# A change to a kernel

A Trainium2 kernel in raw Bass. Each change is traced through the code before it is run; then its result is given, and at the end why.

## The inputs

From the reference program:

~~~python
kernel_name = 'mk_gps_d1_gnn_r8_44b1e4'
~~~

The reference program's inputs, by name, type and shape:

~~~text
x: float32 [1250, 512]
src: int32 [40000]
dst: int32 [40000]
edge_attr_20: float32 [40000, 20]
edge_attr_3: float32 [40000, 3]
edge_weight: float32 [40000]
L0_gnn_W_in2f_s: float32 [128, 128]
L0_gnn_W_in2f_v: float32 [128, 128]
L0_gnn_Wf1: float32 [20, 128]
L0_gnn_bf1: float32 [128]
L0_gnn_Wf2: float32 [128, 768]
L0_gnn_bf2: float32 [768]
L0_gnn_W1_s: float32 [256, 128]
L0_gnn_W1_v: float32 [256, 128]
L0_gnn_W2_s: float32 [128, 128]
L0_gnn_W2_v: float32 [128, 128]
L0_mix_Wq: float32 [512, 512]
L0_mix_Wk: float32 [512, 512]
L0_mix_Wv: float32 [512, 512]
L0_mix_Wo: float32 [512, 512]
L0_mix_bo: float32 [512]
L0_ffn_Ins_tk: float32 [1, 16, 512]
L0_ffn_gate_w: float32 [512, 8]
L0_ffn_expert_w: float32 [8, 512, 512]
L0_ffn_expert_b: float32 [8, 512]
L0_ffn_gamma_w: float32 [8, 512]
L0_ffn_beta_w: float32 [8, 512, 512]
L0_ffn_rmod_w: float32 [512, 8]
~~~

## The kernel

This version passes the check below. Parts that the changes do not touch are left out, as marked.

~~~python
from contextlib import ExitStack
import numpy as np
import concourse.bass as bass
from concourse import mybir
F32 = mybir.dt.float32
F32R = mybir.dt.float32r
BF16 = mybir.dt.bfloat16
I32 = mybir.dt.int32
ALU = mybir.AluOpType
ACT = mybir.ActivationFunctionType
AX_X = mybir.AxisListType.X
ds = bass.ds
# ... lines 13 to 55 left out
def gps_layer(nc, x, src, dst, edge_attr_20, edge_attr_3, edge_weight, W_in2f_s, W_in2f_v, Wf1, bf1, Wf2, bf2,
              W1_s, W1_v, W2_s, W2_v, Wq, Wk, Wv, Wo, bo, Ins_tk, gate_w, expert_w, expert_b, gamma_w, beta_w,
              rmod_w, out):
    N, D = x.shape
# ... lines 60 to 62 left out
    NB = 10
    NT = N // NB
# ... lines 65 to 89 left out
    ROW = D + 2
# ... lines 91 to 97 left out
    with ctx:
        def sb(name, shape, dt=F32):
            return ctx.enter_context(nc.sbuf_tensor(name, shape, dt))
        def sem(name):
            return ctx.enter_context(nc.semaphore(name))
        def sems(name, n):
            return [sem(f"{name}{k}") for k in range(n)]
        PS = ctx.enter_context(nc.psum_tensor("PS", [P, 8, 512], F32))
        X = sb("X", [P, NB, D])
# ... lines 107 to 120 left out
        rstd = small[:, 36:46]
        stats = small[:, 48:108].rearrange("p (t s) -> p t s", s=6)
        aggr = small[:, 108:128].rearrange("p (t s) -> p t s", s=2)
# ... lines 124 to 325 left out
        XF = c4(NB * ROW).rearrange("p (t n) -> p t n", t=NB)
# ... lines 327 to 431 left out
        tab_psum, tab_ready, tab_out = sem("table_psum"), sem("table_ready"), sems("table_out", 2)
        q_psum, k_psum, v_psum = sem("q_psum"), sem("k_psum"), sem("v_psum")
        q_shift, k_shift, q_exp, k_exp = sem("q_shifted"), sem("k_shifted"), sem("q_exp"), sem("k_exp")
        q_norm, k_norm, v_ready = sem("q_normal"), sem("k_normal"), sem("v_ready")
        qT_psum, qT_ready = sem("qT_psum"), sem("qT_ready")
        counts_ready, counts_psum = sem("counts_ready"), sem("counts_psum")
        counts_read, places_ready = sem("counts_read"), sem("spare_places_ready")
        edge_places = sem("edge_places_ready")
        spare_bases = sem("spare_bases_ready")
        runs_ready = sem("run_tables_ready")
        moments, squares = sem("row_means"), sem("row_squares")
        empty_ready, empty_scattered = sem("empty_record_ready"), sem("empty_scattered")
        ctx_psum, ctx_ready = sem("context_psum"), sem("context_added")
        mo_psum, mo_ready = sem("context_wo_psum"), sem("context_wo_ready")
        y_psum, mix_added = sem("mix_psum"), sem("mix_added")
        mi_psum, z_ready = sem("ins_mean_psum"), sem("router_parts_ready")
        router_mix_psum, router_mix_read = sem("router_and_mix_psum"), sem("router_and_mix_read")
        beta_in, beta_used, beta_psum = sems("beta_in", BSL), sem("beta_used"), sem("beta_psum")
        router_ready = sem("router_ready")
        staged, f_staged = sem("edge_columns_staged"), sem("f_staged")
        f_used = sem("f_transposed")
        f_high = sem("f_high_staged")
        fT_ready, z_psum, h_ready = sem("fT_ready"), sem("z_psum"), sem("h_ready")
        log_stage = sem("log_stage")
        hh_ready, hl_ready = sem("h_high_ready"), sem("h_low_ready")
        wf2_l = sem("wf2_low_ready")
        w_psum, w_act, w_dve = sem("filter_psum"), sem("filter_by_act"), sem("filter_by_dve")
        b2_psum, b2_ready = sem("b2_psum"), sem("b2_rows_ready")
        scattered = sems("step_scattered", RING)
        indirect_turn = sem("indirect_turn")
        rec_in = sems("record_in", RBS)
        gathered = sems("quad_gathered", GBS)
        acc_zero = sem("sums_zeroed")
        g_ready, pc_ready = sem("filtered_scalar_ready"), sem("direction_products_ready")
        dot_sum, b_ready = sem("dot_sum"), sem("message_b")
        onehot, d_ready = sem("onehot_ready"), sem("message_d")
        summed, flushed = sem("tile_summed"), sem("group_added")
        we_in = [(wqkv_in[0], 32), (wqkv_in[1], 32), (wqkv_in[2], 32), (wsv_in, 32), (wo_in, 16), (bo_in, 16),
                 (ffn_small_in, 64), (w12_in, 16 * 5)]
        we_split_h, we_split_l = sem("expert_w_high_ready"), sem("expert_w_low_ready")
        aT_psum, aT_ready = sem("sumsT_psum"), sem("sumsT_ready")
        sv_psum, s_abs, s_ln, s_ready = sem("mixed_psum"), sem("s_abs"), sem("s_log"), sem("s_ready")
# ... lines 474 to 480 stand in the diff
        tables = sem("row_tables_filled")
        dispatched = sem("tokens_dispatched")
        total_psum, slots_ready = sem("expert_totals_psum"), sem("slots_ready")
        blank_ready, token_ready = sem("blank_rows_ready"), sem("slot_tokens_ready")
        shift_ready, prob_exp = sem("logits_shifted"), sem("logits_exp")
        comb_ready, combT_psum, combT_ready = sem("combine_ready"), sem("combineT_psum"), sem("combineT_ready")
        bias_psum, bias_added = sem("expert_bias_psum"), sem("expert_bias_added")
        def slot_in(n):
            k = n % XGS
            if n < X8:
                return rec_in[k], all_records(k) + 16 * (n // XGS + 1)
            return gathered[k], all_gathers(k) + 16 * len(range(X8 + k, n + 1, XGS))
        xg_psum, xs_ready = sem("slot_rowsT_psum"), sem("slot_rowsT_ready")
        xl_ready = sem("slot_rowsT_low_ready")
        eo_psum, yb_ready = sem("expert_psum"), sem("expert_rows_ready")
        y_out = [(scattered[k], landed(k)) for k in range(YBS)]
        assert YBS == RING and X8 % XGS == 0
        yg_in = [(beta_in[k], 16 * len([e for e in range(X8) if beta_slot(e) == k])) for k in range(BSL)]
        yg_in += [(s, 32) for s in x_in]
        yg_in += [(rec_in[k], all_records(k)) for k in range(XGS, RBS)]
        yg_in += [(f_in[k], 16 * (len(range(k, CHUNKS, 2)) + (k == (CHUNKS - 1) % 2))) for k in range(2)]
        YGS = len(yg_in)
        def rows_landed(n):
            return [(y_out[k][0], y_out[k][1] + 16 * len(range(k, n, YBS))) for k in range(YBS)]
        def token_rows(t):
            return YE if t < EARLY_TILES else YG[:, t, :]
        final = sem("token_rows_added")
        o_out = sem("output_stored")
        block = ctx.enter_context(nc.Block())
        row_parts = (slice(0, NT // 16 * 16), slice(NT // 16 * 16, NT))
        quads = [(t, min(4, NB - t)) for t in range(0, NB, 4)]
        batches = [(0, 3), (3, 3), (6, 2), (8, 1), (9, 1)]
        PLACED = [t0 + n + 1 for t0, n in batches]
        place_bank = [4 * (t % 2) + 1 for t in PLACED]
        total_bank = 7
        NODE_STEPS = PLACED[-1] + 1
        logit_bank, logit_at = 7, KD * NT
        assert logit_at + X8 <= 512
        COUNT_TILE = 5
        TILE_STEP, PER = 3, 6
        CTX_STEP = TILE_STEP + PER * NB - 1
        WO_STEP = CTX_STEP + 2
        BETA_PER = 2
        early = 4
        beta_step = [CTX_STEP - PER * (early - n) for n in range(early)]
        beta_step += list(range(CTX_STEP, CTX_STEP + X8 * KD // BETA_PER - early))
# ... lines 527 to 549 left out
        def _(sp):
            xv = x.rearrange("(t p) d -> p t d", p=NT)
            def load_x(ts, s):
                for rows in row_parts:
                    sp.dma_start(X[rows, ts, :], xv[rows, ts, :]).then_inc(s, 16)
# ... lines 555 to 636 left out
            for q in range(GROUPS):
# ... lines 638 to 645 left out
                t0 = 0
                for run, at, n in SCHEDULE[q]:
# ... lines 648 to 650 left out
                    sp.dma_start(record_slot(q)[:, t0:t0 + n].rearrange("p t r -> p (t r)"), rows)\
                        .then_inc(rec_in[q % RBS], 16)
                    t0 += n
# ... lines 654 to 686 left out
            for t in range(NB):
                sp.wait_ge(final, 2 * (t + 1))
                sp.wait_ge(bias_added, t + 1)
                for rows in row_parts:
                    sp.dma_start(out[t * NT:(t + 1) * NT, :][rows, :], X[rows, t, :]).then_inc(o_out, 16)
# ... lines 692 to 695 left out
        def _(pool):
            steps = [0]
            def step(ins):
                steps[0] += 1
                ins.then_inc(pool_step, 1)
                pool.wait_ge(pool_step, steps[0])
# ... lines 702 to 746 left out
            step(g.tensor_tensor(wf1_is_low, wf1_marks[:, 0:1], wf1_marks[:, 1:2], ALU.subtract))
# ... lines 748 to 776 left out
            g.tensor_tensor(b2f, b2f, b2scr, ALU.subtract).then_inc(w_ordered, 1)
# ... lines 778 to 795 left out
            def spare_places():
                pool.wait_ge(spare_bases, 1)
                step(g.tensor_tensor(passed, kd.unsqueeze(2).to_broadcast([P, SPARE, NB]),
                                     cpad.unsqueeze(1).to_broadcast([P, SPARE, NB]), ALU.subtract))
# ... lines 800 to 802 left out
                step(g.tensor_tensor(passed[:, :, 0:2], passed[:, :, 0:2], passed[:, :, 2:4], ALU.add))
                step(g.tensor_tensor(passed[:, :, 0:2], passed[:, :, 0:2], passed[:, :, 8:10], ALU.add))
                step(g.tensor_tensor(pd, passed[:, :, 0], passed[:, :, 1], ALU.add))
                step(g.tensor_tensor(pd, pd, kd, ALU.add))
                step(g.tensor_copy(posi[REM:P, FULL:RC1], pd[REM:P, 0:1]))
                g.tensor_copy(posi[:, RC1:NCOL], pd[:, 1:SPARE]).then_inc(places_ready, 1)
                pool.wait_ge(places_ready, 1)
            spare_places()
            pool.wait_ge(empty_ready, 1)
            for n in range(NCOL - LOOPED):
                spare_record(LOOPED + n)
            pool.wait_ge(edge_places, 2)
            for m in range(STEPS):
                scatter(m // RING, m % RING)
            for q in range(GROUPS):
                pool.wait_ge(rec_in[q % RBS], records(q))
                if q >= GBS:
                    pool.wait_ge(pc_ready, tiles(q - GBS + 1))
                    pool.wait_ge(summed, tiles(q - GBS + 1))
                if q == LATE_GATHERS:
                    pool.wait_ge(y_psum, NB)
                pool.sem_inc(indirect_turn, 1)
                for t in range(tiles_in(q)):
                    idx = record_slot(q)[:, t, 4 * C + 4:4 * C + 5].bitcast(I32)
                    g.indirect_dma_start(out=GB[q % GBS][:, t, 1:5, :].rearrange("p k n -> p (k n)"), out_offset=None,
                                         in_=tab_dram, in_offset=bass.IndirectOffsetOnAxis(ap=idx, axis=0))\
                        .then_inc(gathered[q % GBS], 16)
            def fill_tables():
                for k in range(2):
                    g.iota(xrow[:, k, :], pattern=[[P - NT, NB]], base=X8 * REGION + k * NB * (P - NT) - NT,
                           channel_multiplier=1)
                g.iota(own0, pattern=[[P, X8]], base=0, channel_multiplier=0, allow_small_or_imprecise_dtypes=True)
                g.iota(region0, pattern=[[REGION, X8]], base=0, channel_multiplier=0,
                       allow_small_or_imprecise_dtypes=True)
                g.iota(slot_no, pattern=[[1, MORE]], base=0, channel_multiplier=0,
                       allow_small_or_imprecise_dtypes=True)
                g.iota(slot_pos, pattern=[[0, MORE]], base=P, channel_multiplier=1,
                       allow_small_or_imprecise_dtypes=True)
                g.iota(blank_of, pattern=[[0, -(-MORE // BLANKS)], [P, BLANKS]], base=BLANK_ROWS, channel_multiplier=1,
                       allow_small_or_imprecise_dtypes=True)
                g.iota(round_no, pattern=[[1, ROUNDS]], base=1, channel_multiplier=0,
                       allow_small_or_imprecise_dtypes=True)
# ... lines 845 to 853 stand in the diff
                                         in_=XF[:, t, :], in_offset=None).then_inc(dispatched, 16)
# ... lines 855 to 862 stand in the diff
                pool.wait_ge(xg_psum, n - XGS + 1)
                pool.wait_ge(token_ready, n - XGS + 1)
                g.indirect_dma_start(out=XG[:, n % XGS, :], out_offset=None, in_=xs_dram,
                                     in_offset=bass.IndirectOffsetOnAxis(ap=slot_row[:, n - X8:n - X8 + 1], axis=0))\
                    .then_inc(slot_in(n)[0], 16)
            def scatter_slot(n):
                pool.wait_ge(token_ready, n + 1)
                pool.wait_ge(yb_ready, n + 1)
                place = bass.IndirectOffsetOnAxis(ap=token_row[:, n:n + 1], axis=0)
                g.indirect_dma_start(out=ys_dram, out_offset=place, in_=YB[:, n % YBS, :], in_offset=None)\
                    .then_inc(y_out[n % YBS][0], 16)
            for n in range(SLOTS):
                scatter_slot(n)
                if X8 <= n + XGS + 1 < SLOTS:
                    gather_slot(n + XGS + 1)
        @block.scalar
        def _(act):
            a = nc.scalar
            def std_of(ts, part):
                act.wait_ge(var_ready, part + 1)
                a.activation(rstd[0:NT, ts], var_eps[0:NT, ts], ACT.Sqrt).then_inc(std_ready, 1)
            def moments_of(ts):
                for t in ts:
                    if t > 2:
                        act.wait_ge(moments, t - 2)
                    a.activation(b2_rows[0:NT, :], X[0:NT, t, :], ACT.Copy, scale=-1.0 / D,
                                 accum_out=mean[0:NT, t:t + 1]).then_inc(moments, 1)
                for t in ts:
                    act.wait_ge(moments, t - 1)
                    if t > 2:
                        act.wait_ge(squares, t - 2)
                    a.activation(bb[0:NT, :], X[0:NT, t, :], ACT.Square, bias=mean[0:NT, t:t + 1],
                                 accum_out=var_eps[0:NT, t:t + 1]).then_inc(squares, 1)
            def later_std(ts, last):
                act.wait_ge(squares, last - 1)
                a.activation(rstd[0:NT, ts], var_eps[0:NT, ts], ACT.Sqrt, bias=eps_col[0:NT, :], scale=1.0 / D)\
                    .then_inc(std_ready, 1)
            def evac_xT(t):
                act.wait_ge(xT_psum, t + 1)
                a.activation(XTQ[:, t, :, :].rearrange("p k n -> p (k n)"), PS[:, t % 2, 0:KD * NT], ACT.Copy)\
                    .then_inc(xT_ready, 1)
            def table_rows(t):
# ... lines 905 to 1051 left out
            def evac_sums(t):
                act.wait_ge(aT_psum, t + 1)
                if t >= 2:
                    act.wait_ge(sv_psum, t - 1)
                for b in range(2):
                    last = a.activation(AT[:, t % 2, 4 * b:4 * b + 4, 0:NT],
                                        PS[:, 4 * (t % 2) + b, 0:4 * NT].rearrange("p (k n) -> p k n", n=NT), ACT.Copy)
                last.then_inc(aT_ready, 1)
            def ssp_part(t):
                h = t % 2
                act.wait_ge(sv_psum, t + 1)
                if t >= 2:
                    act.wait_ge(s_ready, t - 1)
                a.activation(sz[:, h, 0:NT], PS[:, 4 * h + 2, 0:NT], ACT.Abs).then_inc(s_abs, 1)
                act.wait_ge(s_abs, 2 * t + 1)
                a.activation(sz[:, h, 0:NT], sz[:, h, 0:NT], ACT.Exp, scale=-1.0).then_inc(s_abs, 1)
                act.wait_ge(s_abs, 2 * t + 2)
                a.activation(sz[:, h, 0:NT], sz[:, h, 0:NT], ACT.Ln, bias=half[:, 0:1], scale=0.5).then_inc(s_ln, 1)
            def inverse_std(t):
                act.wait_ge(var2_ready, t + 1)
                r, w, v = rstd[0:NT, t:t + 1], newton[0:NT, t:t + 1], var_eps[0:NT, t:t + 1]
                a.activation(r, v, ACT.Ln).then_inc(std2_step, 1)
                act.wait_ge(std2_step, 5 * t + 1)
                a.activation(r, r, ACT.Exp, scale=-0.5).then_inc(std2_step, 1)
                act.wait_ge(std2_step, 5 * t + 2)
                a.activation(w, r, ACT.Copy, scale=r).then_inc(std2_step, 1)
                act.wait_ge(std2_step, 5 * t + 3)
                a.activation(w, w, ACT.Copy, scale=v).then_inc(std2_step, 1)
                act.wait_ge(std2_step, 5 * t + 4)
                a.activation(w, w, ACT.Copy, scale=-0.5, bias=1.5).then_inc(std2_step, 1)
                act.wait_ge(std2_step, 5 * t + 5)
                a.activation(r, r, ACT.Copy, scale=w).then_inc(rstd2_ready, 1)
            def split_high(e):
                act.wait_ge(we_in[e][0], we_in[e][1] + 16)
                part = slice(e * KD * OUT, (e + 1) * KD * OUT)
                a.activation(we_high[:, part], WR[:, part], ACT.Copy).then_inc(we_split_h, 1)
            def copy_xT(t):
                act.wait_ge(xfT_psum, t + 1)
                if t >= 2:
                    act.wait_ge(logit_psum, t - 1)
                a.activation(xT[:, t % 2, :, :], PS[:, 7, 0:KD * NT].rearrange("p (k n) -> p k n", k=KD), ACT.Copy)\
                    .then_inc(xT_copied, 1)
# ... lines 1094 to 1108 stand in the diff
                act.wait_ge(xg_psum, n + 1)
                if n >= 2:
                    act.wait_ge(eo_psum, n - 1)
                a.activation(xs_high[:, n % 2, :, :].rearrange("p k n -> p (k n)"), PS[:, n % 2, :], ACT.Copy)\
                    .then_inc(xs_ready, 1)
            def slot_result(n):
                act.wait_ge(eo_psum, n + 1)
                if n >= YBS:
                    act.wait_ge(y_out[n % YBS][0], y_out[n % YBS][1] + 16 * (n // YBS))
                a.activation(YB[:, n % YBS, :], PS[:, 2 + n % 2, :], ACT.Copy).then_inc(yb_ready, 1)
            slot_columns(0)
            for n in range(SLOTS):
                if n + 1 < SLOTS:
                    slot_columns(n + 1)
                slot_result(n)
                if n == SHIFT_SLOT:
                    act.wait_ge(shift_ready, 1)
                    a.activation(prob[0:NT], prob[0:NT], ACT.Exp).then_inc(prob_exp, 1)
                if n == COMB_SLOT:
                    for q, (t0, m) in enumerate(quads):
                        act.wait_ge(combT_psum, q + 1)
                        a.activation(comb_t[0:X8, t0:t0 + m, :],
                                     PS[0:X8, 4 + q, 0:m * NT].rearrange("p (t n) -> p t n", t=m),
                                     ACT.Copy).then_inc(combT_ready, 1)
        @block.vector
        def _(dve):
            v = nc.vector
            steps = [0]
            def step(ins):
                steps[0] += 1
                ins.then_inc(dve_step, 1)
                dve.wait_ge(dve_step, steps[0])
            def statistics(ts, part):
                dve.wait_ge(x_in[part], 32)
                for t in ts:
                    last = v.bn_stats(stats[0:NT, t, :], X[0:NT, t, :])
                step(last)
                for t in ts:
                    last = v.bn_aggr(aggr[0:NT, t, :], stats[0:NT, t, :])
                step(last)
                cols = slice(ts[0], ts[-1] + 1)
                v.tensor_scalar(var_eps[0:NT, cols], aggr[0:NT, cols, 1], EPS, None, ALU.add).then_inc(var_ready, 1)
                step(v.tensor_copy(mean[0:NT, cols], aggr[0:NT, cols, 0]))
            def inverse_root(ts, part):
                cols = slice(ts[0], ts[-1] + 1)
                dve.wait_ge(std_ready, part + 1)
                step(v.reciprocal(rstd[0:NT, cols], rstd[0:NT, cols]))
            def normal(t):
                if t >= XNS:
                    dve.wait_ge(xT_psum, t - XNS + 1)
                v.tensor_scalar(XN[0:NT, t % XNS, :], X[0:NT, t, :], mean[0:NT, t:t + 1], rstd[0:NT, t:t + 1],
                                ALU.subtract if t < 2 else ALU.add, ALU.mult).then_inc(xn_ready, 1)
# ... lines 1161 to 1181 left out
            def block_bases():
# ... lines 1183 to 1191 left out
                step(v.tensor_tensor(ustart, ustart, ntile, ALU.subtract))
# ... lines 1193 to 1196 left out
                step(v.tensor_tensor(cpad, first, filled, ALU.subtract))
# ... lines 1198 to 1203 left out
            def run_level(z):
# ... lines 1205 to 1212 left out
                step(v.tensor_tensor(begun, ends[:, z, :], parts, ALU.subtract))
# ... lines 1214 to 1216 left out
                step(v.tensor_tensor(parts, ends[:, z, :], begun, ALU.subtract))
                v.scalar_tensor_tensor(cursor, parts, size, cursor, ALU.mult, ALU.add)
                step(v.scalar_tensor_tensor(rest, parts, -size, rest, ALU.mult, ALU.add))
            def run_tables():
                every = [P, LEVELS, MAXRUNS, NB]
                v.tensor_tensor(shifts, places_of[:, :, 1:NB + 1], places_of[:, :, 0:NB], ALU.subtract)
# ... lines 1223 to 1233 left out
            def shift(bank, dst, mx, psum_ready, t, signal):
# ... lines 1235 to 1239 left out
                v.tensor_tensor(dst.rearrange("p (h d) -> p h d", h=HEADS), src3,
                                mx[0:NT, :].unsqueeze(2).to_broadcast([NT, HEADS, DH]), ALU.subtract)\
# ... lines 1242 to 1249 left out
            def stage_f_low(i, c):
# ... lines 1251 to 1253 left out
                v.tensor_tensor(feature_columns(m)[:, :, LOW_HIGH:BIAS_HIGH], Fe[:, m // CHUNK % 2, first:first + STEP, :],
                                feature_columns(m)[:, :, HIGH_HIGH:LOW_HIGH].bitcast(F32), ALU.subtract)\
# ... lines 1256 to 1291 left out
            v.tensor_tensor(wf2_low[:, :, :], wf2[:, :, :], wf2_high[:, :, :].bitcast(F32), ALU.subtract)\
# ... lines 1293 to 1314 left out
            def low(i, c):
# ... lines 1316 to 1320 left out
                v.tensor_tensor(h_low[:, h, :], hT[:, h, :], h_high[:, h, :].bitcast(F32), ALU.subtract)\
# ... lines 1322 to 1364 left out
            def add_mix(n):
                dve.wait_ge(y_psum, n + 1)
                v.tensor_tensor(X[0:NT, n, :], X[0:NT, n, :], PS[0:NT, 6 + n % 2, :], ALU.add)\
# ... lines 1368 to 1521 left out
                    for c in range(RING):
                        dve.wait_ge(scattered[c], landed(c))
                    dve.wait_ge(empty_scattered, 16 * (NCOL - LOOPED))
                    dve.wait_ge(acc_zero, ZERO_PARTS)
                    scalar_parts(0)
                    for t in range(TPQ):
                        onehot_of(0, t)
                elif n == 7:
                    scalar_parts(1)
                elif n == 8:
                    messages(0)
                    for t in range(TPQ):
                        onehot_of(1, t)
            scalar_parts(2)
            messages(1)
            for t in range(TPQ):
                onehot_of(2, t)
            assert not any(FLUSHED_IN[:3])
            for q in range(3, FLUSH_END):
                new, old = q < GROUPS, q <= GROUPS
                if new:
                    scalar_parts(q)
                    onehot_of(q, 0)
                if old:
                    dot_first(q - 1)
                if old:
                    dot_second(q - 1)
                if new:
                    onehot_of(q, 1)
                if old:
                    message_d(q - 1)
                if new:
                    onehot_of(q, 2)
                if old:
                    message_b(q - 1)
                if new:
                    onehot_of(q, 3)
                for r in FLUSHED_IN[q]:
                    flush(r, LAST_GROUP[r])
            def activate(t):
                dve.wait_ge(s_ln, t + 1)
                if t >= 2:
# ... lines 1564 to 1584 stand in the diff
                    .then_inc(logit_read, 1)
                dve.wait_ge(logit_read, t + 1)
                step(v.scalar_tensor_tensor(lg[0:NT, t, :], raw_logits[0:NT, :], rstd[0:NT, t:t + 1], rgam[0:NT, :],
                                            ALU.mult, ALU.add))
            def choose(b):
                t0, n = batches[b]
                ts = slice(t0, t0 + n)
                mine = lg[0:NT, ts, :].unsqueeze(3).to_broadcast([NT, n, X8, X8])
                others = lg[0:NT, ts, :].unsqueeze(2).to_broadcast([NT, n, X8, X8])
                more, same = cmp_a[0:NT, 0:n], cmp_b[0:NT, 0:n]
                v.tensor_tensor(more, others, mine, ALU.is_gt)
                step(v.tensor_tensor(same, others, mine, ALU.is_equal))
                step(v.tensor_tensor(same, same, tie[0:NT].unsqueeze(1).to_broadcast([NT, n, X8, X8]), ALU.mult))
                step(v.tensor_tensor(more, more, same, ALU.add))
                step(v.reduce_sum(rank[0:NT, ts, :], more, AX_X))
                step(v.tensor_scalar(sel[0:NT, ts, :], rank[0:NT, ts, :], 2.0, None, ALU.is_lt))
                if b == 0:
                    dve.wait_ge(tables, 1)
                for t in range(t0, t0 + n):
                    last = v.tensor_tensor(cum[0:NT, t + 1, :], cum[0:NT, t, :], sel[0:NT, t, :], ALU.add)
                    if t + 1 < t0 + n:
                        step(last)
                last.then_inc(sel_ready, 1)
                for k in range(2):
                    last = v.tensor_scalar(pick[0:NT, k, ts, :], rank[0:NT, ts, :], float(1 - k), None, ALU.is_equal)
                step(last)
                step(v.tensor_tensor(picked[0:NT, 1, ts, :], pick[0:NT, 1, ts, :],
                                     own0[0:NT, :].unsqueeze(1).to_broadcast([NT, n, X8]), ALU.mult))
                step(v.reduce_sum(XF[0:NT, ts, D + 1], picked[0:NT, 1, ts, :], AX_X))
            def rows_of(dest, ts, n):
                both = picked[0:NT, :, ts, :]
                step(v.tensor_tensor(both, pick[0:NT, :, ts, :],
                                     place[0:NT, ts, :].unsqueeze(1).to_broadcast([NT, 2, n, X8]), ALU.mult))
                step(v.reduce_sum(rowf[0:NT, :, ts], both, AX_X))
                return v.tensor_copy(dest[0:NT, :, ts], rowf[0:NT, :, ts])
            def places(b):
                t0, n = batches[b]
                ts = slice(t0, t0 + n)
                dve.wait_ge(place_psum, b + 1)
                step(v.tensor_tensor(place[0:NT, ts, :],
                                     PS[0:NT, place_bank[b], 0:n * X8].rearrange("p (t e) -> p t e", t=n),
                                     region0[0:NT, :].unsqueeze(1).to_broadcast([NT, n, X8]), ALU.add))
                rows_of(xrow, ts, n).then_inc(rows_ready, 1)
            def slot_tables():
# ... lines 1629 to 1655 left out
                v.tensor_tensor(slot_blank, slot_blank, slot_a, ALU.subtract)
# ... lines 1657 to 1659 left out
            def shifted_logits():
                step(v.reduce_max(st1[0:NT, :], lg[0:NT], AX_X))
                v.tensor_tensor(prob[0:NT], lg[0:NT], st1[0:NT, :].unsqueeze(2).to_broadcast([NT, NB, X8]), ALU.subtract)\
                    .then_inc(shift_ready, 1)
            def mixture():
                over_e = st1[0:NT, :].unsqueeze(2).to_broadcast([NT, NB, X8])
                dve.wait_ge(prob_exp, 1)
                step(v.reduce_sum(st1[0:NT, :], prob[0:NT], AX_X))
                step(v.reciprocal(st1[0:NT, :], st1[0:NT, :]))
                step(v.tensor_tensor(prob[0:NT], prob[0:NT], over_e, ALU.mult))
                v.tensor_tensor(comb[0:NT], prob[0:NT], sel[0:NT], ALU.mult).then_inc(comb_ready, 1)
                step(v.tensor_tensor(prob[0:NT], prob[0:NT], gam8[0:NT, :].unsqueeze(1).to_broadcast([NT, NB, X8]),
                                     ALU.mult))
                step(v.tensor_tensor(picked[0:NT], pick[0:NT],
                                     prob[0:NT].unsqueeze(1).to_broadcast([NT, 2, NB, X8]), ALU.mult))
                step(v.reduce_sum(cgk[0:NT], picked[0:NT], AX_X))
            def split_low(e):
                dve.wait_ge(we_split_h, e + 1)
                part = slice(e * KD * OUT, (e + 1) * KD * OUT)
                v.tensor_tensor(we_low[:, part], WR[:, part], we_high[:, part].bitcast(F32), ALU.subtract)\
                    .then_inc(we_split_l, 1)
            def slot_low(n):
                dve.wait_ge(xs_ready, n + 1)
                if n >= 2:
                    dve.wait_ge(eo_psum, n - 1)
                v.tensor_tensor(xs_low[:, n % 2, :, :].rearrange("p k n -> p (k n)"), PS[:, n % 2, :],
                                xs_high[:, n % 2, :, :].rearrange("p k n -> p (k n)").bitcast(F32), ALU.subtract)\
                    .then_inc(xl_ready, 1)
            def slot_tokens(n):
                own = float(P * n) if n < X8 else slot_own[:, n - X8:n - X8 + 1]
                dve.wait_ge(*slot_in(n))
                v.scalar_tensor_tensor(token_row[:, n:n + 1], XG[:, n % XGS, D + 1:D + 2], own, XG[:, n % XGS, D:D + 1],
                                       ALU.is_equal, ALU.add).then_inc(token_ready, 1)
            def add_bias(t):
                dve.wait_ge(bias_psum, t + 1)
                if t < EARLY_ADDED:
                    dve.wait_ge(final, 2 * t + 2)
                v.tensor_tensor(X[0:NT, t, :], X[0:NT, t, :], PS[0:NT, 4 + t % 4, :], ALU.add).then_inc(bias_added, 1)
            def add_rows(t):
                dve.wait_ge(yg_in[t % YGS][0], yg_in[t % YGS][1] + 32 * (t // YGS + 1))
                if t >= EARLY_ADDED:
                    dve.wait_ge(bias_added, t + 1)
                for k in range(2):
                    if k:
# ... lines 1704 to 1717 stand in the diff
                        places(b)
                for b in range(len(batches)):
                    if t == PLACED[b] - 1:
                        choose(b)
            slot_tables()
            split_low(0)
            for n in range(SLOTS):
                slot_low(n)
                slot_tokens(n)
                if n + 1 < X8:
                    split_low(n + 1)
                elif n == SHIFT_SLOT - 1:
                    shifted_logits()
                elif n == SHIFT_SLOT + 2:
                    mixture()
                elif n in ADD_SLOTS:
                    add_rows(ADD_SLOTS.index(n))
            for t in range(EARLY_ADDED, NB):
                for b in range(NB):
                    if max(EARLY_ADDED, b - BIAS_LEAD) == t:
                        add_bias(b)
                add_rows(t)
        @block.tensor
        def _(pe):
            te = nc.tensor
            idn = ident[0:NT, 0:NT]
            pe.wait_ge(consts, 1)
            def transpose_x(t):
                pe.wait_ge(xn_ready, t + 1)
                if t >= 2:
                    pe.wait_ge(xT_ready, t - 1)
                for k in range(KD):
                    src_ap = XN[0:NT, t % XNS, 0:C] if k == 0 else XN[0:NT, t % XNS, C + k - 1:D:3]
                    last = te.transpose(PS[:, t % 2, k * NT:(k + 1) * NT], src_ap, idn)
                last.then_inc(xT_psum, 1)
            transpose_x(0)
            transpose_x(1)
            def table_product(t):
                pe.wait_ge(xT_ready, t + 1)
                if t == 0:
                    pe.wait_ge(wsv_in, 32)
                else:
# ... lines 1760 to 1997 left out
            def first_mixing(t):
                h, bank = t % 2, 4 * (t % 2) + 2
                pe.wait_ge(aT_ready, t + 1)
                if t >= 2:
                    pe.wait_ge(s_ready, t - 1)
                    pe.wait_ge(x1_ready, t - 1)
                for k in range(2):
                    te.matmul(PS[:, bank, 0:NT], w1s[:, k, :], AT[:, h, 7 * k, 0:NT], start=(k == 0), stop=(k == 1))
                for i in range(3):
                    for k in range(2):
                        last = te.matmul(PS[0:NT, bank, (1 + i) * C:(2 + i) * C], AT[:, h, 4 - 3 * k + i, 0:NT],
                                         w1v[:, k, :], start=(k == 0), stop=(k == 1))
                last.then_inc(sv_psum, 1)
            def second_mixing(t):
                pe.wait_ge(s_ready, t + 1)
                if t:
                    pe.wait_ge(x1_ready, t)
                te.matmul(PS[0:NT, 3, 0:C], S1[:, t % 2, 0:NT], w2s[:, :], start=True, stop=True).then_inc(g_psum, 1)
            def transpose_x1(t):
                pe.wait_ge(x1_ready, t + 1)
                if t:
                    pe.wait_ge(xT_copied, t)
                    pe.wait_ge(logit_read, t)
                for k in range(KD):
                    last = te.transpose(PS[:, 7, k * NT:(k + 1) * NT], X[0:NT, t, k * P:(k + 1) * P], idn)
                last.then_inc(xfT_psum, 1)
            def router_logits(t):
                pe.wait_ge(xT_copied, t + 1)
                for k in range(KD):
                    last = te.matmul(PS[0:NT, logit_bank, logit_at:logit_at + X8], xT[:, t % 2, k, :], gate[:, k, :],
                                     start=(k == 0), stop=(k == KD - 1))
                last.then_inc(logit_psum, 1)
            def earlier_choices(b):
                t0, n = batches[b]
                pe.wait_ge(sel_ready, b + 1)
                pe.wait_ge(aT_ready, min(PLACED[b] + 3, NB))
                if b:
                    pe.wait_ge(rows_ready, b)
                chosen, passed = [x[0:NT, t0:t0 + n, :].rearrange("p t e -> p (t e)") for x in (sel, cum)]
                te.matmul(PS[0:NT, place_bank[b], 0:n * X8], ltri[0:NT, 0:NT], chosen, start=True, stop=False)
                te.matmul(PS[0:NT, place_bank[b], 0:n * X8], ones[0:NT, 0:NT], passed, start=False, stop=True)\
                    .then_inc(place_psum, 1)
                if b == len(batches) - 1:
                    pe.wait_ge(xT_copied, NB)
                    pe.wait_ge(logit_read, NB)
                    te.matmul(PS[:, total_bank, 0:X8], ones[0:NT, 0:P], cum[0:NT, NB, :], start=True, stop=True)\
                        .then_inc(total_psum, 1)
            pe.wait_ge(flushed, RUNS)
            transpose_sums(0)
# ... lines 2047 to 2062 stand in the diff
            def slot_transposes(n):
                pe.wait_ge(*slot_in(n))
                if n >= 2:
                    pe.wait_ge(xl_ready, n - 1)
                for k in range(KD):
                    last = te.transpose(PS[:, n % 2, k * P:(k + 1) * P], XG[:, n % XGS, k * P:(k + 1) * P], ident[:, :])
                last.then_inc(xg_psum, 1)
            def slot_product(n):
                if n < X8:
                    word = n * KD * OUT
                    pe.wait_ge(we_split_h, n + 1)
                else:
                    pe.wait_ge(slots_ready, 1)
                    word = pe.value_load(slot_word[0:1, n - X8:n - X8 + 1], min_val=0, max_val=(X8 - 1) * KD * OUT)
                wh, wl = [w[:, ds(word, KD * OUT)].rearrange("p (k n) -> p k n", k=KD) for w in (we_high, we_low)]
                if n >= 2:
                    pe.wait_ge(yb_ready, n - 1)
                terms = [(xs_high, wh, k) for k in range(KD)] + [(xs_high, wl, k) for k in range(KD)]
                terms += [(xs_low, wh, k) for k in range(KD)]
                for j, (x, w, k) in enumerate(terms):
                    if j == 0:
                        pe.wait_ge(xs_ready, n + 1)
                    elif j == KD and n < X8:
                        pe.wait_ge(we_split_l, n + 1)
                    elif j == 2 * KD:
                        pe.wait_ge(xl_ready, n + 1)
                    last = te.matmul(PS[:, 2 + n % 2, :], x[:, n % 2, k, :], w[:, k, :], start=(j == 0),
                                     stop=(j == len(terms) - 1))
                last.then_inc(eo_psum, 1)
            slot_transposes(0)
            for n in range(SLOTS):
                if n + 1 < SLOTS:
                    slot_transposes(n + 1)
                slot_product(n)
                if n == COMB_SLOT:
                    pe.wait_ge(comb_ready, 1)
                    for u in range(NB):
                        last = te.transpose(PS[0:X8, 4 + u // 4, (u % 4) * NT:(u % 4 + 1) * NT], comb[0:NT, u, :], idn)
                        if u % 4 == 3 or u == NB - 1:
                            last.then_inc(combT_psum, 1)
            pe.wait_ge(combT_ready, 3)
            for t in range(NB):
# ... lines 2105 to 2125 left out
~~~

## The check

Each version is built for the chip and then run in the instruction-level simulator with its race detector on. The run must end, and the outputs must be finite and agree with the reference within bounds. A version can fail by a data race, a semaphore race, a deadlock, NaN or inf, wrong values, a read of memory that it has not written, or a refusal by the build. The simulator fills memory that was never written with NaN and refuses most reads of bytes that still belong to an earlier tile. The race detector takes semaphore waits and drains, with what follows from them, as order. Queue order serves between TensorE's matmuls and transposes, except in the row-tile case below; on another engine it does not order a compute instruction's write after an earlier compute instruction's read, whatever the distance. It also counts as data races, when nothing orders them, two engines on one PSUM bank and 32-partition quadrant, reads included; two matmuls from different row tiles of one tiling mode into one bank and quadrant; and two Pool instructions in which different Q7 cores both read or both write the same 16 partitions, the cores being counted from each operand's start partition. A wait on an engine's compute instruction covers its earlier compute instructions. Most reads of SBUF or PSUM bytes last written under another tensor's name are refused, padding included.

## Change 1, to the kernel above

~~~diff
--- before.py
+++ after.py
@@ -474,7 +474,7 @@
         g_psum, x1_ready = sem("gnn_psum"), sem("x1_ready")
         var2_ready, std2_step = sem("var2_ready"), sem("inverse_root_step")
         rstd2_ready = sem("rstd2_ready")
-        xf_ready, xfT_psum = sem("xf_ready"), sem("xfT_psum")
+        xfT_psum = sem("xfT_psum")
         xT_copied = sem("xT_copied")
         logit_psum, logit_read = sem("logit_psum"), sem("logit_read")
         sel_ready, place_psum, rows_ready = sem("choice_ready"), sem("place_psum"), sem("rows_ready")
@@ -845,9 +845,12 @@
                 g.iota(XF[:, :, D], pattern=[[2 * P, NB]], base=0, channel_multiplier=2,
                        allow_small_or_imprecise_dtypes=True)
                 g.memset(cum[0:NT, 0, :], 0.0).then_inc(tables, 1)
+            def normal2(t):
+                pool.wait_ge(rstd2_ready, t + 1)
+                step(g.tensor_scalar(XF[0:NT, t, 0:D], X[0:NT, t, :], aggr[0:NT, t, 0:1], rstd[0:NT, t:t + 1],
+                                     ALU.subtract, ALU.mult))
             def dispatch(t):
                 pool.wait_ge(rows_ready, [b for b, (t0, n) in enumerate(batches) if t0 <= t < t0 + n][0] + 1)
-                pool.wait_ge(xf_ready, t + 1)
                 for k in range(2):
                     g.indirect_dma_start(out=xs_dram,
                                          out_offset=bass.IndirectOffsetOnAxis(ap=xrow[:, k, t:t + 1], axis=0),
@@ -855,8 +858,12 @@
             pool.wait_ge(rstd2_ready, 1)
             fill_tables()
             pool.wait_ge(regions_blank, 16 * (2 * X8 + BLANKS))
-            for t in range(NB):
-                dispatch(t)
+            early = [range(t0, t0 + n) for t0, n in batches[:-2]] + [range(batches[-2][0], NB)]
+            for ts in early:
+                for t in ts:
+                    normal2(t)
+                for t in ts:
+                    dispatch(t)
             pool.wait_ge(dispatched, 16 * 2 * NB)
             pool.wait_ge(slots_ready, 1)
             def gather_slot(n):
@@ -1094,15 +1101,15 @@
             act.wait_ge(summed, NCOL)
             evac_sums(0)
             evac_sums(1)
-            ssp_part(0)
             for t in range(NB + 1):
+                if t < NB:
+                    ssp_part(t)
+                if t >= 1:
+                    copy_xT(t - 1)
                 if t + 2 < NB:
                     evac_sums(t + 2)
-                if t >= 1:
-                    inverse_std(t - 1)
-                    copy_xT(t - 1)
-                if t + 1 < NB:
-                    ssp_part(t + 1)
+                if t < NB:
+                    inverse_std(t)
             for e in range(X8):
                 split_high(e)
             def slot_columns(n):
@@ -1564,21 +1571,19 @@
                     dve.wait_ge(g_psum, t - 1)
                 v.scalar_tensor_tensor(S1[:, t % 2, 0:NT], PS[:, 4 * (t % 2) + 2, 0:NT], 0.0, sz[:, t % 2, 0:NT],
                                        ALU.max, ALU.add).then_inc(s_ready, 1)
-            def add_gnn(t):
+            def add_vectors(t):
                 xi = X[0:NT, t, C:D].rearrange("p (c i) -> p c i", i=3)
                 dve.wait_ge(sv_psum, t + 1)
                 v.tensor_tensor(xi, xi, PS[0:NT, 4 * (t % 2) + 2, C:D].rearrange("p (i c) -> p c i", i=3), ALU.add)
+            def add_scalars(t):
                 dve.wait_ge(g_psum, t + 1)
                 v.tensor_tensor(X[0:NT, t, 0:C], X[0:NT, t, 0:C], PS[0:NT, 3, 0:C], ALU.add).then_inc(x1_ready, 1)
                 dve.wait_ge(x1_ready, t + 1)
                 step(v.bn_stats(stats[0:NT, t, :], X[0:NT, t, :]))
                 step(v.bn_aggr(aggr[0:NT, t, :], stats[0:NT, t, :]))
                 v.tensor_scalar(var_eps[0:NT, t:t + 1], aggr[0:NT, t, 1:2], EPS, None, ALU.add).then_inc(var2_ready, 1)
-            def normal2(t):
+            def read_logits(t):
                 dve.wait_ge(rstd2_ready, t + 1)
-                v.tensor_scalar(XF[0:NT, t, 0:D], X[0:NT, t, :], aggr[0:NT, t, 0:1], rstd[0:NT, t:t + 1], ALU.subtract,
-                                ALU.mult).then_inc(xf_ready, 1)
-            def read_logits(t):
                 dve.wait_ge(logit_psum, t + 1)
                 v.scalar_tensor_tensor(raw_logits[0:NT, :], gate_sum[0:NT, :], aggr[0:NT, t, 0:1],
                                        PS[0:NT, logit_bank, logit_at:logit_at + X8], ALU.mult, ALU.add)\
@@ -1704,14 +1709,13 @@
                         dve.wait_ge(final, 2 * t + 1)
                     v.scalar_tensor_tensor(X[0:NT, t, :], token_rows(t)[0:NT, k * D:(k + 1) * D], cgk[0:NT, k, t:t + 1], X[0:NT, t, :],
                                            ALU.mult, ALU.add).then_inc(final, 1)
-            activate(0)
             for t in range(NODE_STEPS):
                 if t < NB:
-                    add_gnn(t)
-                if t + 1 < NB:
-                    activate(t + 1)
+                    add_vectors(t)
+                if t < NB:
+                    activate(t)
+                    add_scalars(t)
                 if 1 <= t < NB + 1:
-                    normal2(t - 1)
                     read_logits(t - 1)
                 for b in range(len(batches)):
                     if t == PLACED[b]:
@@ -2047,16 +2051,16 @@
             transpose_sums(1)
             first_mixing(0)
             for t in range(NODE_STEPS):
+                if 1 <= t < NB + 1:
+                    transpose_x1(t - 1)
                 if t + 2 < NB:
                     transpose_sums(t + 2)
-                if t + 1 < NB:
-                    first_mixing(t + 1)
-                if 1 <= t < NB + 1:
-                    transpose_x1(t - 1)
                 if t < NB:
                     second_mixing(t)
                 if 1 <= t < NB + 1:
                     router_logits(t - 1)
+                if t + 1 < NB:
+                    first_mixing(t + 1)
                 for b in range(len(batches)):
                     if t == PLACED[b]:
                         earlier_choices(b)
~~~

### Trace

1. Hunks in order.
   - Semaphore `xf_ready` is removed and `xfT_psum` stays.
   - Pool gains `normal2(t)`, which reads X, aggr and rstd and writes XF. `dispatch` loses its `xf_ready` wait. Pool now runs tiles in groups.
   - The ACT loop becomes `ssp_part(t)`, `copy_xT(t-1)`, `evac_sums(t+2)`, `inverse_std(t)`.
   - DVE `add_gnn` is split into `add_vectors` (PSUM bank 4*(t%2)+2) and `add_scalars` (bank 3). `normal2` leaves DVE, and `read_logits` takes over its `rstd2_ready` wait.
   - The DVE loop becomes `add_vectors(t)`, `activate(t)`, `add_scalars(t)`, `read_logits(t-1)`.
   - The PE loop moves `transpose_x1(t-1)` to the front and `first_mixing(t+1)` behind `router_logits(t-1)`.

2. Removed semaphore. Its printed users were the DVE `then_inc(xf_ready, 1)` and the Pool `wait_ge(xf_ready, t + 1)`, and both go. The order from XF write to dispatch is now `step(g.tensor_scalar(...))`, which waits on `pool_step` before the DMA is issued. Column D comes from the earlier iota on Pool. Column D+1 comes from the DVE `reduce_sum` in `choose`, which precedes the `rows_ready` increment in `places`. Dispatch is fully fed for rows 0:NT.

3. Pool operands. X, aggr and rstd are used as SBUF tiles and XF is too, so no PSUM operand appears. The two pointer scalars are `[NT,1]` and of one dtype. All start at partition 0, so each Q7 core keeps its own 16 partitions. Inputs for tile t: rstd is ready at `rstd2_ready` t+1. Through `var2_ready`, that same count follows the bn_aggr of t and the X adds of t. Closed.

4. Does the Pool write of XF meet older contents of that region? Pool already waits `rstd2_ready` 1 before the iota into XF. That count follows `var2_ready` 1, which follows `g_psum` 1 on PE and everything DVE did in the groups. `normal2(0)` comes later still.

5. Can DVE overwrite X[t] before Pool has read it? `add_rows` and `add_bias` come after `slot_tokens` waits in the slot loop. Gathered slots on Pool follow `wait_ge(dispatched, 320)`, which follows every `normal2`. The SP wait that guards slots below X8 stands in left-out lines. Nothing printed points to a fault.

6. Pool groups. Batches are (0,3), (3,3), (6,2), (8,1), (9,1), so the groups are 0-2, 3-5, 6-7 and 8-9. Dispatch 0-2 needs `rows_ready` 1, 3-5 needs 2, 6-7 needs 3, 8 needs 4 and 9 needs 5. DVE's only printed wait on Pool in this loop is `tables` 1, incremented by `fill_tables` before any group. No cycle. The local name `early` shadows the outer `early = 4`; no printed Pool line uses the outer value.

7. Deadlock by trips.
   - t=0: PE has done `first_mixing(0)` (`sv_psum` 1). ACT runs Abs, Exp, Ln of tile 0 (`s_ln` 1). DVE runs `add_vectors(0)`, then `activate(0)` (`s_ready` 1). PE `second_mixing(0)` gives `g_psum` 1, then DVE gives `x1_ready` 1 and `var2_ready` 1, and ACT `inverse_std(0)` can run. PE `first_mixing(1)` needs `aT_ready` 2, from the ACT prologue.
   - t=1: PE `transpose_x1(0)` needs `x1_ready` 1. ACT `ssp_part(1)` needs `sv_psum` 2, present, and `copy_xT(0)` needs `xfT_psum` 1. `second_mixing(1)` needs `s_ready` 2 from DVE, and `router_logits(0)` needs `xT_copied` 1. `first_mixing(2)` needs `aT_ready` 3 from ACT trip 0, whose `aT_psum` 3 came from PE trip 0.
   - t=4, where PLACED = [4,7,9,10,11]: `earlier_choices(0)` needs `aT_ready` 7, that is `evac_sums(6)` in ACT trip 4, fed by PE `transpose_sums(6)` earlier in trip 4. `sel_ready` 1 comes from DVE trip 3.
   - t=10: ACT does only `copy_xT(9)`, and PE `transpose_x1(9)` and `router_logits(9)`. The last batch at t=11 needs `logit_read` 10, from DVE trip 10.
   No cycle shows. The body of `transpose_sums` is left out.

8. Bank reuse on PE. `first_mixing(t)` rewrites bank 4*(t%2)+2 after waiting `x1_ready` t-1 and `s_ready` t-1, which cover both DVE reads and, through `s_ln`, the ACT read of tile t-2. Place bank 1 of batch 0 is read by DVE in trip 4. `transpose_sums(8)` in trip 6 now stands behind `transpose_x1(5)`, which waits `x1_ready` 6, later than that read.

9. Now the split on DVE. Formerly `activate(t)` ran before `add_gnn(t)`, and its `dve.wait_ge(s_ln, t + 1)` stood before the bank read. Now `add_vectors(t)` is first, with only `dve.wait_ge(sv_psum, t + 1)`, and reads `PS[0:NT, 4 * (t % 2) + 2, C:D]`. ACT in `ssp_part(t)` waits the same `act.wait_ge(sv_psum, t + 1)` and reads `PS[:, 4 * h + 2, 0:NT]` for Abs. At t=0 both read bank 2, partitions from 0, once `sv_psum` reaches 1. Does anything else order them?

10. From ACT to DVE: Abs is followed by `s_abs` and then `s_ln`. DVE meets `s_ln` 1 only in `activate(0)`, after `add_vectors(0)`. From DVE to ACT: the ACT chain before Abs holds `summed`, `aT_psum` and `sv_psum`, none of them incremented after `add_vectors(0)`. At t=1, ACT has waited `var2_ready` 1, which precedes `add_vectors(1)`, and both engines again start from `sv_psum` 2, now on bank 6. No wait separates the pair in any trip.

11. Disjoint columns do not excuse it. The Trainium skill's PSUM page states that ScalarE and VectorE on one bank and 32-partition quadrant collide, read against read included, even at disjoint columns. The check counts such a pair as a data race.

12. Weighing. Pool's `normal2`, the loop orders and the bank reuse close on printed waits. The ACT Abs read and the DVE vector add on bank 2 (then 6, alternating) are unordered on every schedule, first at t=0, before any value could matter. The forecast is a PSUM bank conflict reported as a data race.

Verdict before the run: it fails with a data race (chance of passing: 4 in 100).

### Result

The version failed with a data race.

~~~text
PsumBankConflict: PSUM bank conflict (core 0): Activation READ(PS) and the earlier DVE READ(PS) both use PSUM bank 2, partitions 0-31, and nothing orders them: the earlier instruction is DVE instruction #1702 and engine Activation is only synchronized with DVE instructions through #1701.
Prior Instruction I-13851 : DVE TensorTensor wait:S[mixed_psum]>=1 out=[dt.float32@X_set+128:[[5120, 125], [1, 384]]] in=[dt.float32@X_set+128:[[5120, 125], [1, 384]], dt.float32@PS_set+1152:[[4096, 125], [1, 128], [128, 3]]] op=AluOpType.add 
Current Instruction I-9166 : ACT Activation wait:S[mixed_psum]>=1 out=[dt.float32@RR_set+3072:[[44224, 128], [1, 125]]] in=[dt.float32@PS_set+1024:[[4096, 128], [1, 125]], 0, 1, 0] func=ActivationFunctionType.Abs  update:S[s_abs]++1
  F
~~~

## Trying a fix

Steps 9 and 10 found this fault: Activation I-9166 (Abs) and DVE I-13851 (the add in `add_vectors(0)`) each wait only `mixed_psum` >= 1 and read bank 2, partitions 0-31. A DVE wait on the Abs count of `s_abs`, 2t + 1, orders every tile.

~~~diff
--- before.py
+++ after.py
@@ -1573,4 +1573,5 @@
                                        ALU.max, ALU.add).then_inc(s_ready, 1)
             def add_vectors(t):
+                dve.wait_ge(s_abs, 2 * t + 1)
                 xi = X[0:NT, t, C:D].rearrange("p (c i) -> p c i", i=3)
                 dve.wait_ge(sv_psum, t + 1)
~~~

Abs of tile t makes `s_abs` 2t + 1; the Exp that increments next waits for that count, so the new wait has no semaphore race. ACT reaches Abs of tile t on `sv_psum` t + 1, `s_ready` t - 1 and `var2_ready` t, all met before DVE trip t, so no cycle. Exp and Ln leave PSUM alone. The remaining risk is a hidden second fault in left-out lines or in Pool's moved `normal2`. Chance of passing: 85 in 100.

The patched version passed the check.

The run confirms that the count of `s_abs` closes the reported pair without a deadlock; the patched version was not run on a chip. The patch cures the fault; the vector add of a tile can no longer run before or beside that tile's `Abs`, but it still need not wait for `Exp` and `Ln`. The kept `sv_psum` wait is now redundant. The forecast's "all met before DVE trip t" is too strong: PE may raise `sv_psum` to t + 1 after that trip begins, but none of the three counts needs DVE trip t. The forecast also passes over the waits of `copy_xT(t-2)` and `evac_sums(t+1)`, which stand before `Abs` of tile t on ACT; the body of `transpose_sums`, which feeds the second, is left out, so that no cycle runs through it rests on the passing run.

## Why change 1 failed

In the passing kernel `activate(t)` stood before `add_gnn(t)`, and its `dve.wait_ge(s_ln, t + 1)` put the vector add after `Abs`, `Exp` and `Ln`. The rule that decides the case, two engines on one bank and 32-partition quadrant with reads included, comes from the check, and the Trainium skill's PSUM page agrees: on a chip the two reads could return wrong data when they overlap. This kernel was not run on one.

The trace in hindsight. The right cause was reached: step 9 found the lost wait and step 10 showed that no order replaces it. The failing run reported the pair at the first trip only; the same pair on bank 6 at t=1 rests on the code. Step 5 rested in part on left-out waits for slots below X8, step 7 on the left-out body of `transpose_sums`, and step 2 covers only rows 0:NT of a dispatch that reads all rows of XF. Step 12 is therefore too strong where it says that Pool's `normal2`, the loop orders and the bank reuse close on printed waits. Step 7 also leaves out `earlier_choices(3)`, which PE runs at t=10. The pass of the patched version, which keeps Pool's `normal2` and the new loop orders, settles those doubts for the check, though not for the chip.

To carry over. When a PSUM access is moved ahead of another instruction on its engine, check whether that instruction's wait was what separated it from another engine's access to the same bank and quadrant, reads against reads and disjoint columns included.
